# GIN layer then basis-decomposed relational graph convolution with sorted edge aggregation

A Trainium2 kernel in raw Bass, and a series of changes to it. Each change is traced through the code, then its result is given.

The vector engine ranks the edges into buckets of two node tiles. One-hot matmuls on the tensor engine then scatter the edge codes into PSUM banks 6 and 7, for three sorts in turn. `read_sorted` and `decode` turn those sums into row numbers and keys, the sync engine stages the rows, and the GpSimd queue gathers them. In `add_up` the tensor engine multiplies gathered rows by `node_hot` selectors into banks 0 to 6, partly interleaved with the batches of the next sort. A dense phase applies the MLP, the normalisation and the relation weights, and stores the result for the third aggregation. Counting semaphores order the engines: `batch_used` starts at 2 for the two sort buffers, and `nhot_used` starts at `RING[0]` = 40 and counts finished chunks.

## The inputs

The reference program's inputs, by name, type and shape:

~~~text
x: float32 [3125, 128]
src: int32 [50000]
dst: int32 [50000]
edge_type_16: int32 [50000]
L0_gnn_eps: float32 [1]
L0_gnn_W1: float32 [128, 128]
L0_gnn_b1: float32 [128]
L0_gnn_W2: float32 [128, 128]
L0_gnn_b2: float32 [128]
L1_gnn_bases: float32 [8, 128, 128]
L1_gnn_coefficients: float32 [16, 8]
L1_gnn_w_self: float32 [128, 128]
~~~

## The kernel

This version passes the check below.

~~~python
import numpy as np
import concourse.bass as bass
from concourse import mybir
from contextlib import ExitStack
F32 = mybir.dt.float32
F16 = mybir.dt.float16
BF16 = mybir.dt.bfloat16
I32 = mybir.dt.int32
ALU = mybir.AluOpType
ACT = mybir.ActivationFunctionType
AX = mybir.AxisListType
N_NODES, N_EDGES, D, N_REL, N_BASES = 3125, 50000, 128, 16, 8
P = 128
TILES = 25
NP = N_NODES // TILES
DIV_MUL, DIV_SHIFT = 5243, 17
BUCKETS = -(-TILES // 2)
WIDE = 2 * NP
EC = 400
EP = N_EDGES // EC
SORTS = [(0, 0, 144, 8, 5), (0, 144, 256, 11, 4), (1, 0, 400, 4, 6)]
COLS = [cols for _, _, cols, _, _ in SORTS]
GROUP = [group for *_, group, _ in SORTS]
GROUPS = [groups for *_, groups in SORTS]
RING = [a * b for a, b in zip(GROUP, GROUPS)]
MOST = [(EP * cols + BUCKETS * (P - 1)) // P for cols in COLS]
ROUNDS = [-(-most // ring) for most, ring in zip(MOST, RING)]
CHUNKS = [rounds * ring for rounds, ring in zip(ROUNDS, RING)]
CHUNKS_BEFORE = [sum(CHUNKS[:s]) for s in range(3)]
COLS_BEFORE = [sum(COLS[:s]) for s in range(3)]
WIDEST = max(CHUNKS)
HOTS = [10, 11, 12]
assert all(ring % hots == 0 for ring, hots in zip(RING, HOTS))
GROW = [-(-group // 4) * 4 for group in GROUP]
BATCH = 8
BATCH_BUFS = 2
BESIDE_ROUNDS = [0, 3, 5]
PER_ROUND = [0] + [COLS[s] // (BATCH * BESIDE_ROUNDS[s]) // BATCH_BUFS * BATCH_BUFS for s in (1, 2)]
AHEAD = [COLS[s] // BATCH - BESIDE_ROUNDS[s] * PER_ROUND[s] for s in range(3)]
BATCHES_BEFORE = [c // BATCH for c in COLS_BEFORE]
assert all(n % BATCH_BUFS == 0 for n in PER_ROUND) and all(c % BATCH == 0 for c in COLS)
BIG = 1000.0
BANK = 512
BT = BANK // D
NBANK = -(-TILES // BT)
SPLIT = 112
EPS = 1e-5
BASES_FIRST = 6
Z_LAG = 6
def build(nc, x, src, dst, etype, eps, W1, b1, W2, b2, bases, coef, w_self, out):
    ctx = ExitStack()
    with ctx:
        def sb(name, shape, dt):
            return ctx.enter_context(nc.sbuf_tensor(name, shape, dt))
        def sem(name):
            return ctx.enter_context(nc.semaphore(name))
        h_table = nc.dram_tensor("h_table", [N_NODES, D], F32).ap()
        z_table = nc.dram_tensor("z_table", [N_NODES * N_REL, D], F32).ap()
        iota_i = sb("iota_i", [P, BANK], I32)
        pidx_i = sb("pidx_i", [P, 4], I32)
        iota_f = sb("iota_f", [P, BANK], F32)
        iota_h = sb("iota_h", [P, BANK], F16)
        iota_run = sb("iota_run", [P, P, BATCH], F16)
        pidx = sb("pidx", [P, 4], F32)
        ident = sb("ident", [P, P], F32)
        before = sb("before", [P, P], F32)
        ones = sb("ones", [P, P], F32)
        zeros_h = sb("zeros_h", [P, P], F16)
        w1_sb = sb("w1_sb", [D, D], F32)
        w2_sb = sb("w2_sb", [D, D], F32)
        ws_sb = sb("ws_sb", [D, D], F32)
        wsT = sb("wsT", [D, D], F32)
        b1_sb = sb("b1_sb", [D, 1], F32)
        b2_sb = sb("b2_sb", [NP, 1, D], F32)
        eps1 = sb("eps1", [P, 1], F32)
        coef_sb = sb("coef_sb", [P, N_REL * N_BASES], F32)
        bases_sb = sb("bases_sb", [D, N_BASES, D], F32)
        w_rel = sb("w_rel", [D, N_REL, D], F32)
        ends_i = [sb("dst_i", [EP, EC], I32), sb("src_i", [EP, EC], I32)]
        dst_i, src_i = ends_i
        type_i = sb("type_i", [EP, EC], I32)
        t0 = sb("t0", [EP, EC], I32)
        t1 = sb("t1", [EP, EC], I32)
        low_i = sb("low_i", [EP, EC], I32)
        bucket_h = sb("bucket_h", [EP, EC], F16)
        row_i = sb("row_i", [EP, EC], I32)
        scratch = sb("scratch", [P, BUCKETS * EC // 2], F32)
        member_flat = scratch[0:EP, :].bitcast(BF16)
        s0, s1, s2 = (scratch[:, i * WIDEST:(i + 1) * WIDEST].bitcast(I32) for i in range(3))
        pad_f = scratch[:, 3 * WIDEST:4 * WIDEST]
        spare = sb("spare", [P, 8736], F32)
        pos_i = sb("pos_i", [EP, EC], I32)
        chunk_f = [sb(f"chunk_f{l}", [EP, EC], F32) for l in range(2)]
        place_h = [sb(f"place_h{l}", [EP, EC], F16) for l in range(2)]
        code_a = [sb(f"code_a{l}", [EP, EC], F16) for l in range(2)]
        code_b = [sb(f"code_b{l}", [EP, EC], F32) for l in range(2)]
        count = sb("count", [EP, BUCKETS], F32)
        lower = sb("lower", [EP, BUCKETS], F32)
        adjust = sb("adjust", [EP, BUCKETS], F32)
        need_i = sb("need_i", [P, BUCKETS], I32)
        need_f = sb("need_f", [P, BUCKETS], F32)
        upto = sb("upto", [P, BUCKETS], F32)
        le_scr = sb("le_scr", [P, BUCKETS], F32)
        tile_of = sb("tile_of", [P, 4], F32)
        tile_off = [sb(f"tile_off{s}", [1, ROUNDS[s] * GROUPS[s], GROW[s]], I32) for s in range(3)]
        chunk_hot = sb("chunk_hot", [EP, BATCH_BUFS, BATCH, WIDEST], F16)
        place_hot = sb("place_hot", [EP, BATCH_BUFS, P, BATCH], F16)
        place_val_a = sb("place_val_a", [EP, BATCH_BUFS, P, BATCH], F16)
        place_val_b = sb("place_val_b", [EP, BATCH_BUFS, BATCH, P], F16)
        row_of = [sb(f"row_of{s}", [P, CHUNKS[s]], I32) for s in range(3)]
        key_of = [sb(f"key_of{s}", [P, CHUNKS[s]], F32) for s in range(3)]
        row_stage = sb("row_stage", [P, max(GROUPS), max(GROUP)], I32)
        gathered = sb("gathered", [P, max(RING), D], F32)
        node_hot = sb("node_hot", [P, max(HOTS), WIDE], F32)
        x_sb = sb("x_sb", [NP, TILES, D], F32)
        h_sb = sb("h_sb", [NP, TILES, D], F32)
        stats = sb("stats", [NP, TILES, 6], F32)
        mv = sb("mv", [NP, TILES, 2], F32)
        sd = sb("sd", [NP, TILES], F32)
        rstd = sb("rstd", [NP, TILES], F32)
        row_sum = sb("row_sum", [NP, TILES], F32)
        square_sum = sb("square_sum", [NP, TILES], F32)
        neg_mean = sb("neg_mean", [NP, TILES, 1], F32)
        rstd0 = sb("rstd0", [NP, TILES, 1], F32)
        epsc = sb("epsc", [P, 1], F32)
        w_part = gathered[:, 0:N_REL, :]
        z_stage = spare[0:NP, 0:4 * 1024].rearrange("p (s n) -> p s n", s=4)
        h2T = spare[:, 4096:4096 + TILES * NP]
        featT = spare[:, 7224:7724]
        hidT = spare[:, 7724:8224]
        y_sum = spare[0:NP, 8224:8224 + BT * D].rearrange("p (t d) -> p t d", d=D)
        ps = ctx.enter_context(nc.psum_tensor("ps", [P, 8, BANK], F32))
        psf = ps[:, :, :].rearrange("p b c -> p (b c)")
        LASTB = NBANK - 1
        USED = (TILES - BT * LASTB) * D
        pre_ps = ps[0:EP, 7, 448:448 + BUCKETS]
        tot_ps = ps[:, 7, 480:480 + BUCKETS]
        room = BANK - USED
        sort_regions = []
        for w in CHUNKS:
            parts = [(0, 0, w, ps[:, 7, 0:w]), (1, 0, min(w, room), ps[:, LASTB, USED:USED + min(w, room)])]
            if w > room:
                parts.append((1, room, w, ps[:, 7, w:w + w - room]))
            sort_regions.append(parts)
        ld_edge, ld_type, ld_x, ld_w, ld_c = sem("ld_edge"), sem("ld_type"), sem("ld_x"), sem("ld_w"), sem("ld_c")
        iota_done = sem("iota_done")
        consts_done = sem("consts_done")
        v = sem("v")
        a = sem("a")
        count_ready = sem("count_ready")
        prefix_done = sem("prefix_done")
        tileof_ready = sem("tileof_ready")
        tilerow_done = sem("tilerow_done")
        toff_ready = sem("toff_ready")
        place_ready = sem("place_ready")
        batch_ready = sem("batch_ready")
        val_ready = sem("val_ready")
        batch_used = sem("batch_used")
        sorted_read = sem("sorted_read")
        decoded = sem("decoded")
        staged = [[sem(f"staged{l}_{g}") for g in range(GROUPS[l])] for l in range(3)]
        begun = sem("begun")
        got = [[sem(f"got{l}_{g}") for g in range(GROUPS[l])] for l in range(3)]
        nhot_ready = sem("nhot_ready")
        nhot_used = sem("nhot_used")
        var_ready = sem("var_ready")
        sd_ready = sem("sd_ready")
        rstd0_ready = sem("rstd0_ready")
        centred = sem("centred")
        norm_ready = sem("norm_ready")
        h_ready = sem("h_ready")
        h_stored = sem("h_stored")
        rst_ready = sem("rst_ready")
        featT_ps = sem("featT_ps")
        featT_ready = sem("featT_ready")
        hid_ps = sem("hid_ps")
        hid_ready = sem("hid_ready")
        y_ps = sem("y_ps")
        y_used = sem("y_used")
        h2T_ps = sem("h2T_ps")
        h2T_ready = sem("h2T_ready")
        wsT_ps = sem("wsT_ps")
        wsT_ready = sem("wsT_ready")
        wrel_ready = sem("wrel_ready")
        z_ps = sem("z_ps")
        z_even, z_odd = sem("z_even"), sem("z_odd")
        z_stored = [sem(f"z_stored{s}") for s in range(4)]
        self_ps = sem("self_ps")
        self_used = sem("self_used")
        out_ready = sem("out_ready")
        out_stored = sem("out_stored")
        x_rows = x.rearrange("(p t) d -> p t d", t=TILES)
        h_rows = h_table.rearrange("(p t) d -> p t d", t=TILES)
        z_rows = z_table.rearrange("(p t r) d -> p t (r d)", t=TILES, r=N_REL)
        out_rows = out.rearrange("(p t) d -> p t d", t=TILES)
        PARTS = ((0, SPLIT), (SPLIT, NP))
        groups = [(BT * g, min(TILES, BT * (g + 1))) for g in range(NBANK)]
        def z_half(n):
            return psf[0:NP, (4 + 2 * (n % 2)) * BANK:(6 + 2 * (n % 2)) * BANK]
        def batches_ahead(engine, s, sort_batch, taken=0):
            buf = BATCHES_BEFORE[s] + taken
            turns = (AHEAD[s] - taken) // BATCH_BUFS
            if turns:
                with engine.Fori(0, turns) as r:
                    for b in range(BATCH_BUFS):
                        sort_batch(s, r * BATCH_BUFS + (taken + b), (buf + b) % BATCH_BUFS)
            for b in range(taken + turns * BATCH_BUFS, AHEAD[s]):
                sort_batch(s, b, (BATCHES_BEFORE[s] + b) % BATCH_BUFS)
        def rounds_beside(engine, s, group_work, sort_batch):
            if BESIDE_ROUNDS[s + 1]:
                with engine.Fori(0, BESIDE_ROUNDS[s + 1]) as r:
                    for g in range(GROUPS[s]):
                        for b in range(g * PER_ROUND[s + 1] // GROUPS[s], (g + 1) * PER_ROUND[s + 1] // GROUPS[s]):
                            sort_batch(s + 1, r * PER_ROUND[s + 1] + (AHEAD[s + 1] + b),
                                       (BATCHES_BEFORE[s + 1] + AHEAD[s + 1] + b) % BATCH_BUFS)
                        group_work(s, g, r)
        def rounds_rest(engine, s, group_work):
            beside = (BESIDE_ROUNDS + [0])[s + 1]
            if beside < ROUNDS[s]:
                with engine.Fori(beside, ROUNDS[s]) as r:
                    for g in range(GROUPS[s]):
                        group_work(s, g, r)
        block = ctx.enter_context(nc.Block())
        def stage_rows(sp, s):
            sp.wait_ge(decoded, s + 1)
            if s:
                for g in range(GROUPS[s]):
                    sp.wait_ge(nhot_used, CHUNKS_BEFORE[s] - RING[s - 1] + min((g + 1) * GROUP[s], RING[s - 1]) + RING[0])
                    sp.dma_start(row_stage[:, g, 0:GROUP[s]],
                                 row_of[s][:, g * GROUP[s]:(g + 1) * GROUP[s]]).then_inc(staged[s][g], 16)
            with nc.sync.Fori(min(s, 1), ROUNDS[s]) as r:
                for g in range(GROUPS[s]):
                    sp.wait_ge(nhot_used, r * RING[s] + (CHUNKS_BEFORE[s] + (g + 1) * GROUP[s] + RING[0] - RING[s]))
                    sp.dma_start(row_stage[:, g, 0:GROUP[s]],
                                 row_of[s][:, bass.ds(r * RING[s] + g * GROUP[s], GROUP[s])]).then_inc(staged[s][g], 16)
        @block.sync
        def _(sp):
            for t, d in ((dst_i, dst), (src_i, src)):
                sp.dma_start(t[:, :], d.rearrange("(p c) -> p c", c=EC)).then_inc(ld_edge, 16)
            for p0, p1 in PARTS:
                sp.dma_start(x_sb[p0:p1, :, :], x_rows[p0:p1, :, :]).then_inc(ld_x, 16)
            sp.dma_start(coef_sb[:, :], coef.rearrange("(o r) b -> o (r b)", o=1).to_broadcast([P, N_REL * N_BASES])).then_inc(ld_c, 16)
            sp.dma_start(bases_sb[:, :, :], bases.rearrange("b i o -> i b o")).then_inc(ld_c, 16)
            sp.dma_start(type_i[:, :], etype.rearrange("(p c) -> p c", c=EC)).then_inc(ld_type, 16)
            sp.dma_start(w1_sb[:, :], W1).then_inc(ld_w, 16)
            sp.dma_start(w2_sb[:, :], W2).then_inc(ld_w, 16)
            sp.dma_start(ws_sb[:, :], w_self).then_inc(ld_w, 16)
            sp.dma_start(b1_sb[:, :], b1.rearrange("(p o) -> p o", o=1)).then_inc(ld_w, 16)
            sp.dma_start(b2_sb[:, 0, :], b2.rearrange("(o d) -> o d", o=1).to_broadcast([NP, D])).then_inc(ld_w, 16)
            sp.dma_start(eps1[:, :], eps.rearrange("(o d) -> o d", o=1).to_broadcast([P, 1])).then_inc(ld_w, 16)
            sp.wait_ge(h_ready, 1)
            for p0, p1 in PARTS:
                sp.dma_start(h_rows[p0:p1, :, :], h_sb[p0:p1, :, :]).then_inc(h_stored, 16)
            stage_rows(sp, 0)
            stage_rows(sp, 1)
            for t in range(TILES):
                for half in range(2):
                    slot = (2 * t + half) % 4
                    if half == 0:
                        sp.wait_ge(z_even, t + 1)
                    else:
                        sp.wait_ge(z_odd, t + 1)
                    for p0, p1 in PARTS:
                        sp.dma_start(z_rows[p0:p1, t, half * 1024:(half + 1) * 1024],
                                     z_stage[p0:p1, slot, :]).then_inc(z_stored[slot], 16)
            stage_rows(sp, 2)
            for g in range(NBANK):
                sp.wait_ge(out_ready, g + 1)
                a0, a1 = groups[g]
                for p0, p1 in PARTS:
                    sp.dma_start(out_rows[p0:p1, a0:a1, :], x_sb[p0:p1, a0:a1, :]).then_inc(out_stored, 16)
            sp.wait_ge(out_stored, 32 * NBANK)
        @block.gpsimd
        def _(pool):
            pool.iota(iota_i[:, :], [[1, BANK]], base=0, channel_multiplier=0).then_inc(iota_done, 1)
            pool.iota(pidx_i[:, :], [[P, 4]], base=0, channel_multiplier=1).then_inc(iota_done, 1)
            def add_bases(b0, b1):
                for b in range(b0, b1):
                    base = bases_sb[:, b:b + 1, :].to_broadcast([D, N_REL, D])
                    share = coef_sb[:, :].rearrange("p (r b) -> p r b", b=N_BASES)[:, :, b:b + 1].to_broadcast([D, N_REL, D])
                    pool.tensor_tensor((w_part if b else w_rel)[:, :, :], base, share, ALU.mult).then_inc(wrel_ready, 1)
                    if b:
                        pool.wait_ge(wrel_ready, 2 * b)
                        pool.tensor_tensor(w_rel[:, :, :], w_rel[:, :, :], w_part[:, :, :], ALU.add).then_inc(wrel_ready, 1)
                        pool.wait_ge(wrel_ready, 2 * b + 1)
            pool.wait_ge(ld_c, 32)
            add_bases(0, 2)
            pool.wait_ge(rstd0_ready, 1)
            pool.tensor_tensor(h_sb[:, :, :], x_sb[:, :, :], neg_mean[:, :, :].to_broadcast([NP, TILES, D]),
                               ALU.add).then_inc(centred, 1)
            pool.wait_ge(centred, 1)
            pool.tensor_tensor(h_sb[:, :, :], h_sb[:, :, :], rstd0[:, :, :].to_broadcast([NP, TILES, D]),
                               ALU.mult).then_inc(centred, 1)
            pool.wait_ge(centred, 2)
            pool.tensor_scalar(h_sb[:, :, :], h_sb[:, :, :], 0.0, None, ALU.max).then_inc(h_ready, 1)
            add_bases(2, BASES_FIRST)
            for s in range(3):
                table = h_table if s < 2 else z_table
                if s == 2:
                    pool.wait_ge(nhot_used, RING[0] + CHUNKS_BEFORE[2])
                    add_bases(BASES_FIRST, N_BASES)
                    for q in range(3):
                        pool.wait_ge(z_stored[q], 32 * ((2 * TILES - q + 3) // 4))
                with nc.gpsimd.Fori(0, ROUNDS[s]) as r:
                    for g in range(GROUPS[s]):
                        if s < 2:
                            pool.wait_ge(h_stored, 32)
                        else:
                            pool.wait_ge(z_stored[3], 32 * ((2 * TILES - 3 + 3) // 4))
                        pool.wait_ge(staged[s][g], r * 16 + 16)
                        pool.sem_inc(begun, 1)
                        for i in range(GROUP[s]):
                            pool.indirect_dma_start(
                                gathered[:, g * GROUP[s] + i, :], None, table,
                                bass.IndirectOffsetOnAxis(ap=row_stage[:, g, i:i + 1], axis=0)).then_inc(got[s][g], 16)
        @block.scalar
        def _(act):
            done = 0
            def own(ins):
                nonlocal done
                ins.then_inc(a, 1)
                done += 1
                act.wait_ge(a, done)
            act.wait_ge(consts_done, 1)
            act.wait_ge(ld_x, 32)
            for t in range(TILES):
                last = nc.scalar.activation(h_sb[:, t, :], x_sb[:, t, :], ACT.Copy, accum_out=row_sum[:, t:t + 1])
            own(last)
            own(nc.scalar.activation(neg_mean[:, :, 0], row_sum[:, :], ACT.Copy, scale=-1.0 / D))
            for t in range(TILES):
                last = nc.scalar.activation(h_sb[:, t, :], x_sb[:, t, :], ACT.Square, bias=neg_mean[:, t, :],
                                            accum_out=square_sum[:, t:t + 1])
            own(last)
            nc.scalar.activation(sd[:, :], square_sum[:, :], ACT.Sqrt, bias=epsc[0:NP, :], scale=1.0 / D).then_inc(sd_ready, 1)
            def sort_batch(s, batch, buf):
                l, c0, *_ = SORTS[s]
                act.wait_ge(place_ready, batch + (BATCHES_BEFORE[s] + 1))
                for i in range(BATCH):
                    nc.scalar.activation(place_val_b[:, buf, i, :], place_hot[:, buf, :, i], ACT.Copy,
                                         scale=code_b[l][:, bass.ds(batch * BATCH + (c0 + i), 1)]).then_inc(val_ready, 1)
            batches_ahead(nc.scalar, 0, sort_batch)
            for s in (1, 2):
                batches_ahead(nc.scalar, s, sort_batch)
                with nc.scalar.Fori(0, BESIDE_ROUNDS[s]) as r:
                    for b in range(PER_ROUND[s]):
                        sort_batch(s, r * PER_ROUND[s] + (AHEAD[s] + b), (BATCHES_BEFORE[s] + AHEAD[s] + b) % BATCH_BUFS)
            for step in range(NBANK + Z_LAG):
                g = step - 1
                if 0 <= g < NBANK:
                    act.wait_ge(hid_ps, g + 1)
                    w = (groups[g][1] - groups[g][0]) * NP
                    nc.scalar.activation(hidT[:, 0:w], ps[:, 2, 0:w], ACT.Relu, bias=b1_sb[:, :]).then_inc(hid_ready, 1)
                g = step
                if 0 <= g < NBANK:
                    act.wait_ge(featT_ps, g + 1)
                    w = (groups[g][1] - groups[g][0]) * NP
                    nc.scalar.copy(featT[:, 0:w], ps[:, g % 2, 0:w]).then_inc(featT_ready, 1)
                g = step - 3
                if 0 <= g < NBANK:
                    a0, a1 = groups[g]
                    act.wait_ge(var_ready, g + 1)
                    nc.scalar.activation(sd[:, a0:a1], mv[:, a0:a1, 1], ACT.Sqrt, bias=epsc[0:NP, :]).then_inc(sd_ready, 1)
                g = step - 4
                if 0 <= g < NBANK:
                    a0, a1 = groups[g]
                    act.wait_ge(norm_ready, g + 1)
                    nc.scalar.activation(h_sb[:, a0:a1, :], h_sb[:, a0:a1, :], ACT.Relu).then_inc(h_ready, 1)
                g = step - 5
                if 0 <= g < NBANK:
                    a0, a1 = groups[g]
                    act.wait_ge(h2T_ps, g + 1)
                    nc.scalar.copy(h2T[:, a0 * NP:a1 * NP], ps[:, g % 2, 0:(a1 - a0) * NP]).then_inc(h2T_ready, 1)
                g = step - Z_LAG
                if 0 <= g < NBANK:
                    for t in range(*groups[g]):
                        n = 2 * t + 1
                        act.wait_ge(z_ps, n + 1)
                        if n >= 4:
                            act.wait_ge(z_stored[n % 4], 32 * (n // 4))
                        nc.scalar.copy(z_stage[:, n % 4, :], z_half(n)).then_inc(z_odd, 1)
        @block.vector
        def _(dve):
            done = 0
            def own(ins):
                nonlocal done
                ins.then_inc(v, 1)
                done += 1
                dve.wait_ge(v, done)
            V = nc.vector
            dve.wait_ge(iota_done, 2)
            V.tensor_copy(iota_f[:, :], iota_i[:, :])
            V.tensor_copy(iota_h[:, :], iota_i[:, :])
            V.memset(ones[:, :], 1.0)
            V.memset(zeros_h[:, :], 0.0)
            V.memset(epsc[:, :], EPS)
            for l in range(2):
                V.memset(place_h[l][:, :], 0.0)
                V.memset(code_a[l][:, :], 0.0)
            V.tensor_copy(iota_run[:, :, :],
                          iota_i[:, 0:P].rearrange("p (v o) -> p v o", o=1).to_broadcast([P, P, BATCH]))
            own(V.tensor_copy(pidx[:, :], pidx_i[:, :]))
            V.tensor_scalar(ident[:, :], iota_f[:, 0:P], pidx[:, 0:1], None, ALU.is_equal)
            V.tensor_scalar(before[:, :], iota_f[:, 0:P], pidx[:, 0:1], None, ALU.is_gt).then_inc(consts_done, 1)
            def norm(n, a0, a1):
                dve.wait_ge(sd_ready, n + 1)
                own(V.reciprocal(rstd[:, a0:a1], sd[:, a0:a1]))
                for t in range(a0, a1):
                    last = V.tensor_scalar(h_sb[:, t, :], x_sb[:, t, :], mv[:, t, 0:1], rstd[:, t:t + 1],
                                           ALU.subtract, ALU.mult)
                last.then_inc(norm_ready, 1)
            def mean_var(a0, a1):
                for t in range(a0, a1):
                    last = V.bn_stats(stats[:, t, :], x_sb[:, t, :])
                own(last)
                for t in range(a0, a1):
                    last = V.bn_aggr(mv[:, t, :], stats[:, t, :])
                last.then_inc(var_ready, 1)
            dve.wait_ge(ld_edge, 32)
            def rank_views(s):
                l, c0, cols, *_ = SORTS[s]
                cs = slice(c0, c0 + cols)
                row = (src_i if l == 0 else row_i)[:, cs]
                member_f = member_flat[:, 0:BUCKETS * cols]
                running_f = spare[0:EP, 0:BUCKETS * cols]
                return l, cs, row, low_i[:, cs], t0[:, cs], t1[:, cs], member_f, running_f
            def rank_count(s):
                l, cs, row, low, scr0, scr1, member_f, running_f = rank_views(s)
                cols = COLS[s]
                key = ends_i[l][:, cs]
                member = member_f.rearrange("p (b c) -> p b c", c=cols)
                running = running_f.rearrange("p (b c) -> p b c", c=cols)
                if l == 1:
                    dve.wait_ge(ld_type, 16)
                    own(V.scalar_tensor_tensor(row, dst_i[:, cs], float(N_REL), type_i[:, cs], ALU.mult, ALU.add))
                own(V.tensor_scalar(scr0, key, float(DIV_MUL), None, ALU.mult))
                own(V.tensor_scalar(low, scr0, DIV_SHIFT, None, ALU.logical_shift_right))
                own(V.scalar_tensor_tensor(scr0, low, -float(TILES), key, ALU.mult, ALU.add))
                V.tensor_scalar(scr1, scr0, 1, None, ALU.bitwise_and)
                own(V.tensor_scalar(scr0, scr0, 1, None, ALU.logical_shift_right))
                own(V.scalar_tensor_tensor(low, scr1, float(NP), low, ALU.mult, ALU.add))
                own(V.tensor_copy(bucket_h[:, cs], scr0))
                for b in range(BUCKETS):
                    last = V.tensor_scalar(member[:, b, :], bucket_h[:, cs], float(b), None, ALU.is_equal)
                own(last)
                own(V.tensor_tensor_scan(running_f, member_f, member_f, 0.0, ALU.add, ALU.bypass))
                V.tensor_copy(count[:, 0:1], running[:, 0, cols - 1:cols])
                V.tensor_tensor(count[:, 1:BUCKETS], running[:, 1:BUCKETS, cols - 1], running[:, 0:BUCKETS - 1, cols - 1],
                                ALU.subtract).then_inc(count_ready, 1)
                dve.wait_ge(prefix_done, s + 1)
                dve.wait_ge(count_ready, s + 1)
                V.tensor_copy(lower[:, :], pre_ps)
                own(V.tensor_scalar(need_i[:, :], tot_ps, float(P - 1), None, ALU.add))
                own(V.tensor_scalar(need_i[:, :], need_i[:, :], 7, None, ALU.logical_shift_right))
                own(V.tensor_copy(need_f[:, :], need_i[:, :]))
                own(V.tensor_tensor_scan(upto[:, :], need_f[:, :], need_f[:, :], 0.0, ALU.add, ALU.bypass))
                for q in range(4):
                    own(V.tensor_scalar(le_scr[:, :], upto[:, :], pidx[:, q:q + 1], 0.0, ALU.is_le, ALU.add,
                                        accum_out=tile_of[:, q:q + 1]))
                V.tensor_scalar(tile_of[:, :], tile_of[:, :], float(BUCKETS - 1), float(2 * D), ALU.min, ALU.mult).then_inc(tileof_ready, 1)
                own(V.tensor_tensor(need_f[:, :], upto[:, :], need_f[:, :], ALU.subtract))
                own(V.scalar_tensor_tensor(adjust[:, :], need_f[0:EP, :], float(P), lower[:, :], ALU.mult, ALU.add))
                own(V.scalar_tensor_tensor(adjust[:, :], adjust[:, :], -1.0, count[:, :], ALU.add, ALU.add))
                own(V.tensor_tensor(adjust[:, :], adjust[:, :], running[:, :, cols - 1], ALU.subtract))
                dve.wait_ge(tilerow_done, s + 1)
                V.tensor_copy(tile_off[s][:, :, 0:GROUP[s]],
                              ps[0:1, 7, 0:CHUNKS[s]].rearrange("p (g i) -> p g i", i=GROUP[s])).then_inc(toff_ready, 1)
            def rank_place(s):
                l, cs, row, low, scr0, scr1, member_f, running_f = rank_views(s)
                spot = pos_i[:, cs]
                member = member_f.rearrange("p (b c) -> p b c", c=COLS[s])
                running = running_f.rearrange("p (b c) -> p b c", c=COLS[s])
                for b in range(BUCKETS):
                    last = V.scalar_tensor_tensor(running[:, b, :], running[:, b, :], adjust[:, b:b + 1], member[:, b, :],
                                                  ALU.add, ALU.mult)
                own(last)
                own(V.tensor_reduce(chunk_f[l][:, cs], running.rearrange("p b c -> p c b"), AX.X, ALU.add))
                own(V.tensor_copy(spot, chunk_f[l][:, cs]))
                V.tensor_scalar(scr0, spot, 7, None, ALU.logical_shift_right)
                own(V.tensor_scalar(scr1, spot, P - 1, None, ALU.bitwise_and))
                V.tensor_copy(chunk_f[l][:, cs], scr0)
                own(V.tensor_copy(place_h[l][:, cs], scr1))
                V.tensor_scalar(scr0, row, 8, 4, ALU.logical_shift_right, ALU.logical_shift_left)
                own(V.tensor_scalar(scr1, low, 4, None, ALU.logical_shift_right))
                own(V.scalar_tensor_tensor(scr0, scr0, 1.0, scr1, ALU.add, ALU.add))
                own(V.tensor_scalar(scr1, scr0, 2048.0, -4096.0, ALU.is_gt, ALU.mult))
                own(V.tensor_tensor(code_a[l][:, cs], scr0, scr1, ALU.add))
                V.tensor_scalar(scr0, row, 255, 4, ALU.bitwise_and, ALU.logical_shift_left)
                own(V.tensor_scalar(scr1, low, 15, None, ALU.bitwise_and))
                own(V.scalar_tensor_tensor(code_b[l][:, cs], scr0, -2048.0, scr1, ALU.add, ALU.add))
            def sort_batch(s, batch, buf):
                l, c0, *_ = SORTS[s]
                dve.wait_ge(batch_used, batch + (BATCHES_BEFORE[s] + 1))
                run = bass.ds(batch * BATCH + c0, BATCH)
                V.tensor_tensor(place_hot[:, buf, :, :], iota_run[0:EP, :, :],
                                place_h[l][:, run].rearrange("p (o c) -> p o c", o=1).to_broadcast([EP, P, BATCH]),
                                ALU.is_equal).then_inc(place_ready, 1)
                for i in range(BATCH):
                    V.tensor_scalar(chunk_hot[:, buf, i, 0:CHUNKS[s]], iota_h[0:EP, 0:CHUNKS[s]],
                                    chunk_f[l][:, bass.ds(batch * BATCH + (c0 + i), 1)], None, ALU.is_equal)
                dve.wait_ge(place_ready, batch + (BATCHES_BEFORE[s] + 1))
                V.tensor_tensor(place_val_a[:, buf, :, :], place_hot[:, buf, :, :],
                                code_a[l][:, run].rearrange("p (o c) -> p o c", o=1).to_broadcast([EP, P, BATCH]),
                                ALU.mult).then_inc(batch_ready, 1)
            def read_sorted(s):
                dve.wait_ge(batch_used, BATCH_BUFS + BATCHES_BEFORE[s] + COLS[s] // BATCH)
                if s:
                    dve.wait_ge(nhot_used, RING[0] + CHUNKS_BEFORE[s - 1] + BESIDE_ROUNDS[s] * RING[s - 1])
                w = CHUNKS[s]
                pa = ps[:, 7, 0:w]
                V.tensor_scalar(s0[:, 0:w], pa, -1.0, None, ALU.add)
                V.tensor_scalar(s2[:, 0:w], pa, 0.0, 4096.0, ALU.is_lt, ALU.mult)
                last = V.tensor_scalar(pad_f[:, 0:w], pa, 0.0, BIG, ALU.is_equal, ALU.mult)
                for k, c0, c1, where in sort_regions[s]:
                    if k == 1:
                        last = V.tensor_scalar(s1[:, c0:c1], where, 2048.0, None, ALU.add)
                last.then_inc(sorted_read, 1)
                dve.wait_ge(sorted_read, s + 1)
                if s < 2:
                    V.memset(ps[:, LASTB, USED:BANK], 0.0)
            def decode(s):
                w = CHUNKS[s]
                own(V.tensor_tensor(s0[:, 0:w], s0[:, 0:w], s2[:, 0:w], ALU.add))
                own(V.tensor_scalar(s0[:, 0:w], s0[:, 0:w], 0.0, None, ALU.max))
                own(V.tensor_scalar(s2[:, 0:w], s0[:, 0:w], 4, 8, ALU.logical_shift_right, ALU.logical_shift_left))
                own(V.tensor_scalar(row_of[s][:, :], s1[:, 0:w], 4, None, ALU.logical_shift_right))
                V.tensor_tensor(row_of[s][:, :], row_of[s][:, :], s2[:, 0:w], ALU.add).then_inc(decoded, 1)
                dve.wait_ge(decoded, s + 1)
                own(V.tensor_scalar(s0[:, 0:w], s0[:, 0:w], 15, 4, ALU.bitwise_and, ALU.logical_shift_left))
                own(V.tensor_scalar(s1[:, 0:w], s1[:, 0:w], 15, None, ALU.bitwise_and))
                own(V.tensor_tensor(pad_f[:, 0:w], pad_f[:, 0:w], s0[:, 0:w], ALU.add))
                own(V.tensor_tensor(key_of[s][:, :], pad_f[:, 0:w], s1[:, 0:w], ALU.add))
            def node_hots(s, g, r):
                for i in range(GROUP[s]):
                    k = g * GROUP[s] + i
                    dve.wait_ge(nhot_used, r * RING[s] + (CHUNKS_BEFORE[s] + k + 1 + RING[0] - HOTS[s]))
                    V.tensor_scalar(node_hot[:, k % HOTS[s], :], iota_f[:, 0:WIDE], key_of[s][:, bass.ds(r * RING[s] + k, 1)],
                                    None, ALU.is_equal).then_inc(nhot_ready, 1)
            rank_count(0)
            rank_place(0)
            for b in range(BATCH_BUFS):
                sort_batch(0, b, b)
            dve.wait_ge(sd_ready, 1)
            V.reciprocal(rstd0[:, :, 0], sd[:, :]).then_inc(rstd0_ready, 1)
            batches_ahead(nc.vector, 0, sort_batch, BATCH_BUFS)
            read_sorted(0)
            decode(0)
            rank_count(1)
            for s in (1, 2):
                rank_place(s)
                batches_ahead(nc.vector, s, sort_batch)
                if s > 1:
                    dve.wait_ge(nhot_used, RING[0] + CHUNKS_BEFORE[s - 1])
                rounds_beside(nc.vector, s - 1, node_hots, sort_batch)
                read_sorted(s)
                decode(s)
                if s < 2:
                    rank_count(s + 1)
                rounds_rest(nc.vector, s - 1, node_hots)
            dve.wait_ge(ld_w, 96)
            own(V.tensor_scalar(eps1[:, :], eps1[:, :], 1.0, None, ALU.add))
            dve.wait_ge(nhot_used, RING[0] + CHUNKS_BEFORE[2])
            for g, (a0, a1) in enumerate(groups):
                V.scalar_tensor_tensor(h_sb[:, a0:a1, :], h_sb[:, a0:a1, :], eps1[0:NP, :],
                                       psf[0:NP, a0 * D:a1 * D].rearrange("p (t d) -> p t d", d=D),
                                       ALU.mult, ALU.add).then_inc(rst_ready, 1)
            for step in range(NBANK + Z_LAG):
                g = step - 2
                if 0 <= g < NBANK:
                    a0, a1 = groups[g]
                    y = y_sum[:, 0:a1 - a0, :]
                    dve.wait_ge(y_ps, g + 1)
                    V.tensor_tensor(y, ps[0:NP, 3, 0:(a1 - a0) * D].rearrange("p (t d) -> p t d", d=D),
                                    b2_sb[:, :, :].to_broadcast([NP, a1 - a0, D]), ALU.add).then_inc(y_used, 1)
                    dve.wait_ge(y_used, g + 1)
                    own(V.scalar_tensor_tensor(x_sb[:, a0:a1, :], y, 0.0, x_sb[:, a0:a1, :], ALU.max, ALU.add))
                    mean_var(a0, a1)
                g = step - 3
                if 0 <= g < NBANK:
                    norm(g + 1, *groups[g])
                g = step - Z_LAG
                if 0 <= g < NBANK:
                    for t in range(*groups[g]):
                        n = 2 * t
                        dve.wait_ge(z_ps, n + 1)
                        if n >= 4:
                            dve.wait_ge(z_stored[n % 4], 32 * (n // 4))
                        V.tensor_copy(z_stage[:, n % 4, :], z_half(n)).then_inc(z_even, 1)
            dve.wait_ge(wsT_ps, 1)
            V.tensor_copy(wsT[:, :], ps[:, 7, 0:D]).then_inc(wsT_ready, 1)
            for g, (a0, a1) in enumerate(groups):
                dve.wait_ge(self_ps, g + 1)
                V.tensor_tensor(x_sb[:, a0:a1, :], x_sb[:, a0:a1, :],
                                ps[0:NP, g, 0:(a1 - a0) * D].rearrange("p (t d) -> p t d", d=D), ALU.add).then_inc(self_used, 1)
            dve.wait_ge(self_used, NBANK)
            rounds_rest(nc.vector, 2, node_hots)
            dve.wait_ge(nhot_used, RING[0] + sum(CHUNKS))
            for g, (a0, a1) in enumerate(groups):
                V.tensor_tensor(x_sb[:, a0:a1, :], x_sb[:, a0:a1, :],
                                psf[0:NP, a0 * D:a1 * D].rearrange("p (t d) -> p t d", d=D), ALU.add).then_inc(out_ready, 1)
        @block.tensor
        def _(pe):
            T = nc.tensor
            pe.sem_inc(nhot_used, RING[0])
            pe.sem_inc(batch_used, BATCH_BUFS)
            pe.wait_ge(consts_done, 1)
            def zero_bank(b):
                return T.matmul(ps[:, b, :], zeros_h[:, :], iota_h[:, :], start=True, stop=False, skip_group_check=True)
            def rank_sums(l):
                pe.wait_ge(count_ready, l + 1)
                T.matmul(pre_ps, before[0:EP, 0:EP], count[:, :], start=True, stop=True)
                T.matmul(tot_ps, ones[0:EP, :], count[:, :], start=True, stop=True).then_inc(prefix_done, 1)
                pe.wait_ge(tileof_ready, l + 1)
                for q in range(-(-CHUNKS[l] // P)):
                    w = min(P, CHUNKS[l] - q * P)
                    last = T.matmul(ps[0:1, 7, q * P:q * P + w], tile_of[:, q:q + 1], ident[:, 0:w], start=True, stop=True)
                last.then_inc(tilerow_done, 1)
                pe.wait_ge(toff_ready, l + 1)
            def sort_batch(s, batch, buf):
                pe.wait_ge(batch_ready, batch + (BATCHES_BEFORE[s] + 1))
                for i in range(BATCH):
                    n = batch * BATCH + (COLS_BEFORE[s] + i + 1)
                    for k, c0, c1, where in sort_regions[s]:
                        if k:
                            pe.wait_ge(val_ready, n)
                        val = place_val_b[:, buf, i, :] if k else place_val_a[:, buf, :, i]
                        last = T.matmul(where, val, chunk_hot[:, buf, i, c0:c1], start=False, stop=False,
                                        skip_group_check=True)
                last.then_inc(batch_used, 1)
            def add_up(s, g, r):
                _, offs = nc.values_load_multi_w_load_instructions(
                    tile_off[s][0:1, bass.ds(r * GROUPS[s] + g, 1), 0:GROUP[s]].rearrange("p g i -> p (g i)"),
                    engines=[mybir.EngineType.PE], min_val=0, max_val=(BUCKETS - 1) * 2 * D,
                    skip_runtime_bounds_check_because="the row is cut to the last bucket")
                pe.wait_ge(got[s][g], r * (16 * GROUP[s]) + 16 * GROUP[s])
                for i in range(GROUP[s]):
                    k = g * GROUP[s] + i
                    pe.wait_ge(nhot_ready, r * RING[s] + (CHUNKS_BEFORE[s] + k + 1))
                    for half in range(2):
                        last = T.matmul(psf[0:NP, bass.ds(offs[i] + half * D, D)],
                                        node_hot[:, k % HOTS[s], half * NP:(half + 1) * NP], gathered[:, k, :],
                                        start=False, stop=False, skip_group_check=True)
                    last.then_inc(nhot_used, 1)
            rank_sums(0)
            for b in range(8):
                zero_bank(b)
            batches_ahead(nc.tensor, 0, sort_batch)
            pe.wait_ge(decoded, 1)
            rank_sums(1)
            zero_bank(7)
            for s in (1, 2):
                batches_ahead(nc.tensor, s, sort_batch)
                rounds_beside(nc.tensor, s - 1, add_up, sort_batch)
                pe.wait_ge(decoded, s + 1)
                if s < 2:
                    rank_sums(s + 1)
                    zero_bank(7)
                rounds_rest(nc.tensor, s - 1, add_up)
            pe.wait_ge(wrel_ready, 2 * N_BASES - 1)
            for step in range(NBANK + Z_LAG):
                g = step
                if 0 <= g < NBANK:
                    a0, a1 = groups[g]
                    pe.wait_ge(rst_ready, g + 1)
                    if g >= Z_LAG:
                        pe.wait_ge(h2T_ready, g - 5)
                    for t in range(a0, a1):
                        last = T.transpose(ps[:, g % 2, (t - a0) * NP:(t - a0 + 1) * NP], h_sb[:, t, :], ident[0:NP, 0:NP])
                    last.then_inc(featT_ps, 1)
                g = step - 2
                if 0 <= g < NBANK:
                    a0, a1 = groups[g]
                    pe.wait_ge(hid_ready, g + 1)
                    pe.wait_ge(rst_ready, min(NBANK, g + 4))
                    if g:
                        pe.wait_ge(y_used, g)
                    for t in range(a0, a1):
                        c = (t - a0) * D
                        last = T.matmul(ps[0:NP, 3, c:c + D], hidT[:, (t - a0) * NP:(t - a0 + 1) * NP], w2_sb[:, :],
                                        start=True, stop=True)
                    last.then_inc(y_ps, 1)
                g = step - 1
                if 0 <= g < NBANK:
                    w = (groups[g][1] - groups[g][0]) * NP
                    pe.wait_ge(rst_ready, min(NBANK, g + 3))
                    pe.wait_ge(ld_w, 96)
                    pe.wait_ge(featT_ready, g + 1)
                    if g:
                        pe.wait_ge(hid_ready, g)
                    T.matmul(ps[:, 2, 0:w], w1_sb[:, :], featT[:, 0:w], start=True, stop=True).then_inc(hid_ps, 1)
                g = step - 5
                if 0 <= g < NBANK:
                    a0, a1 = groups[g]
                    pe.wait_ge(h_ready, g + 2)
                    pe.wait_ge(featT_ready, min(NBANK, step))
                    if g >= 2:
                        pe.wait_ge(h2T_ready, g - 1)
                    for t in range(a0, a1):
                        last = T.transpose(ps[:, g % 2, (t - a0) * NP:(t - a0 + 1) * NP], h_sb[:, t, :], ident[0:NP, 0:NP])
                    last.then_inc(h2T_ps, 1)
                g = step - Z_LAG
                if 0 <= g < NBANK:
                    pe.wait_ge(h2T_ready, g + 1)
                    for t in range(*groups[g]):
                        for half in range(2):
                            if t:
                                pe.wait_ge(z_odd if half else z_even, t)
                            for q in range(2):
                                last = T.matmul(z_half(half)[:, q * BANK:(q + 1) * BANK], h2T[:, t * NP:(t + 1) * NP],
                                                w_rel[:, half * 8 + q * 4:half * 8 + q * 4 + 4, :], start=True, stop=True)
                            last.then_inc(z_ps, 1)
            pe.wait_ge(z_even, TILES)
            pe.wait_ge(z_odd, TILES)
            pe.wait_ge(ld_w, 96)
            T.transpose(ps[:, 7, 0:D], ws_sb[:, :], ident[:, :]).then_inc(wsT_ps, 1)
            pe.wait_ge(wsT_ready, 1)
            for g, (a0, a1) in enumerate(groups):
                for t in range(a0, a1):
                    last = T.matmul(ps[0:NP, g, (t - a0) * D:(t - a0 + 1) * D], h2T[:, t * NP:(t + 1) * NP], wsT[:, :],
                                    start=True, stop=True)
                last.then_inc(self_ps, 1)
            pe.wait_ge(self_used, NBANK)
            for b in range(NBANK):
                zero_bank(b)
            rounds_rest(nc.tensor, 2, add_up)
_INS = ["x", "src", "dst", "edge_type_16", "L0_gnn_eps", "L0_gnn_W1", "L0_gnn_b1", "L0_gnn_W2", "L0_gnn_b2",
        "L1_gnn_bases", "L1_gnn_coefficients", "L1_gnn_w_self"]
def kernel(**inputs):
    import concourse.bacc as _bacc
    from concourse.bass_utils import run_bass_kernel_spmd as _run
    nc = _bacc.Bacc("TRN2", target_bir_lowering=False, num_devices=1)
    arrays, args = {}, []
    for name in _INS:
        a = np.ascontiguousarray(inputs[name])
        arrays[f"in_{name}"] = a
        args.append(nc.dram_tensor(f"in_{name}", a.shape, mybir.dt.from_np(a.dtype), kind="ExternalInput").ap())
    out = nc.dram_tensor("out", (N_NODES, D), F32, kind="ExternalOutput").ap()
    build(nc, *args, out)
    r = _run(nc, [arrays], core_ids=[0])
    return r.results[0]["out"]
~~~

## The check

Each version is built for the chip and then run in the instruction-level simulator with its race detector on. The run must end, and the outputs must be finite and agree with the reference within bounds. A version can fail by a data race (a PSUM bank conflict among them), a semaphore race, a deadlock, NaN or inf, wrong values, a read of memory that it has not written, or a refusal by the build. The simulator fills memory that was never written with NaN and refuses most reads of bytes that still belong to an earlier tile.

## Change 1, to the kernel above

~~~diff
--- before.py
+++ after.py
@@ -34,7 +34,7 @@
 GROW = [-(-group // 4) * 4 for group in GROUP]
 BATCH = 8
 BATCH_BUFS = 2
-BESIDE_ROUNDS = [0, 3, 5]
+BESIDE_ROUNDS = [0, 3, 6]
 PER_ROUND = [0] + [COLS[s] // (BATCH * BESIDE_ROUNDS[s]) // BATCH_BUFS * BATCH_BUFS for s in (1, 2)]
 AHEAD = [COLS[s] // BATCH - BESIDE_ROUNDS[s] * PER_ROUND[s] for s in range(3)]
 BATCHES_BEFORE = [c // BATCH for c in COLS_BEFORE]
@@ -210,10 +210,10 @@
             if BESIDE_ROUNDS[s + 1]:
                 with engine.Fori(0, BESIDE_ROUNDS[s + 1]) as r:
                     for g in range(GROUPS[s]):
+                        group_work(s, g, r)
                         for b in range(g * PER_ROUND[s + 1] // GROUPS[s], (g + 1) * PER_ROUND[s + 1] // GROUPS[s]):
                             sort_batch(s + 1, r * PER_ROUND[s + 1] + (AHEAD[s + 1] + b),
                                        (BATCHES_BEFORE[s + 1] + AHEAD[s + 1] + b) % BATCH_BUFS)
-                        group_work(s, g, r)
         def rounds_rest(engine, s, group_work):
             beside = (BESIDE_ROUNDS + [0])[s + 1]
             if beside < ROUNDS[s]:
@@ -553,9 +553,9 @@
                 rounds_beside(nc.vector, s - 1, node_hots, sort_batch)
                 read_sorted(s)
                 decode(s)
+                rounds_rest(nc.vector, s - 1, node_hots)
                 if s < 2:
                     rank_count(s + 1)
-                rounds_rest(nc.vector, s - 1, node_hots)
             dve.wait_ge(ld_w, 96)
             own(V.tensor_scalar(eps1[:, :], eps1[:, :], 1.0, None, ALU.add))
             dve.wait_ge(nhot_used, RING[0] + CHUNKS_BEFORE[2])
@@ -651,10 +651,10 @@
                 batches_ahead(nc.tensor, s, sort_batch)
                 rounds_beside(nc.tensor, s - 1, add_up, sort_batch)
                 pe.wait_ge(decoded, s + 1)
+                rounds_rest(nc.tensor, s - 1, add_up)
                 if s < 2:
                     rank_sums(s + 1)
                     zero_bank(7)
-                rounds_rest(nc.tensor, s - 1, add_up)
             pe.wait_ge(wrel_ready, 2 * N_BASES - 1)
             for step in range(NBANK + Z_LAG):
                 g = step
~~~

The change raises BESIDE_ROUNDS[2] to 6, puts group_work ahead of the sort batches in rounds_beside, and runs rounds_rest before rank_count and rank_sums. Two things are to be checked: whether every engine still takes the batches of each sort in one order with matching chunk_hot and place_val buffers, and whether read_sorted's nhot_used wait still covers every add_up on bank LASTB issued before it.

`PER_ROUND` is [0, 10, 8] and `AHEAD` is [18, 2, 2]. Sort 1 takes batches 0–1 and then `r * 10 + 2` to `r * 10 + 11`, two per group over five groups. Sort 2 takes 0–1 and then `r * 8 + 2` to `r * 8 + 9`, two per group over four. The scalar loop uses the same formulas. Every offset and `BATCHES_BEFORE` = [0, 18, 50] is even, so the buffer is the batch's parity on all three engines. Vector and tensor share `rounds_beside`, so both run `group_work` first.

`read_sorted(1)` waits for 40 + 3 * 40 = 160, which is the initial 40 plus the three rounds of `add_up` queued before it. Round four stands behind `pe.wait_ge(decoded, s + 1)`, so it cannot touch bank 6 early. `read_sorted(2)` waits for 40 + 160 + 6 * 44 = 464. That is every chunk of sorts 0 and 1, since `rounds_rest(0)` precedes `rank_sums(2)` and `rounds_rest(1)` has no trips. `rank_count(2)` and `rank_sums(2)` both follow the same forty chunks, so neither engine waits for work queued behind its own wait.

Verdict: it passes the check.

Result: the version passed the check.

## Change 2, on top of change 1

~~~diff
--- before.py
+++ after.py
@@ -35,10 +35,11 @@
 BATCH = 8
 BATCH_BUFS = 2
 BESIDE_ROUNDS = [0, 3, 6]
+BETWEEN = [0, 0, 3]
 PER_ROUND = [0] + [COLS[s] // (BATCH * BESIDE_ROUNDS[s]) // BATCH_BUFS * BATCH_BUFS for s in (1, 2)]
-AHEAD = [COLS[s] // BATCH - BESIDE_ROUNDS[s] * PER_ROUND[s] for s in range(3)]
+ALONE = [COLS[s] // BATCH - BESIDE_ROUNDS[s] * PER_ROUND[s] for s in range(3)]
 BATCHES_BEFORE = [c // BATCH for c in COLS_BEFORE]
-assert all(n % BATCH_BUFS == 0 for n in PER_ROUND) and all(c % BATCH == 0 for c in COLS)
+assert all(n % BATCH_BUFS == 0 for n in PER_ROUND + ALONE[1:]) and all(c % BATCH == 0 for c in COLS)
 BIG = 1000.0
 BANK = 512
 BT = BANK // D
@@ -197,23 +198,30 @@
         groups = [(BT * g, min(TILES, BT * (g + 1))) for g in range(NBANK)]
         def z_half(n):
             return psf[0:NP, (4 + 2 * (n % 2)) * BANK:(6 + 2 * (n % 2)) * BANK]
-        def batches_ahead(engine, s, sort_batch, taken=0):
-            buf = BATCHES_BEFORE[s] + taken
-            turns = (AHEAD[s] - taken) // BATCH_BUFS
+        def batches_alone(engine, s, sort_batch, taken=0):
+            first = BETWEEN[s] * PER_ROUND[s] + taken
+            last = BETWEEN[s] * PER_ROUND[s] + ALONE[s]
+            turns = (last - first) // BATCH_BUFS
             if turns:
                 with engine.Fori(0, turns) as r:
                     for b in range(BATCH_BUFS):
-                        sort_batch(s, r * BATCH_BUFS + (taken + b), (buf + b) % BATCH_BUFS)
-            for b in range(taken + turns * BATCH_BUFS, AHEAD[s]):
+                        sort_batch(s, r * BATCH_BUFS + (first + b), (BATCHES_BEFORE[s] + first + b) % BATCH_BUFS)
+            for b in range(first + turns * BATCH_BUFS, last):
                 sort_batch(s, b, (BATCHES_BEFORE[s] + b) % BATCH_BUFS)
         def rounds_beside(engine, s, group_work, sort_batch):
-            if BESIDE_ROUNDS[s + 1]:
-                with engine.Fori(0, BESIDE_ROUNDS[s + 1]) as r:
+            between = BETWEEN[s + 1]
+            for r0, r1, taken in ((0, between, 0), (between, BESIDE_ROUNDS[s + 1], ALONE[s + 1])):
+                if taken:
+                    batches_alone(engine, s + 1, sort_batch)
+                if r0 == r1:
+                    continue
+                with engine.Fori(r0, r1) as r:
                     for g in range(GROUPS[s]):
                         group_work(s, g, r)
-                        for b in range(g * PER_ROUND[s + 1] // GROUPS[s], (g + 1) * PER_ROUND[s + 1] // GROUPS[s]):
-                            sort_batch(s + 1, r * PER_ROUND[s + 1] + (AHEAD[s + 1] + b),
-                                       (BATCHES_BEFORE[s + 1] + AHEAD[s + 1] + b) % BATCH_BUFS)
+                        share = [min(k, GROUPS[s] - 1) * PER_ROUND[s + 1] // (GROUPS[s] - 1) for k in (g, g + 1)]
+                        for b in range(*share):
+                            sort_batch(s + 1, r * PER_ROUND[s + 1] + (taken + b),
+                                       (BATCHES_BEFORE[s + 1] + taken + b) % BATCH_BUFS)
         def rounds_rest(engine, s, group_work):
             beside = (BESIDE_ROUNDS + [0])[s + 1]
             if beside < ROUNDS[s]:
@@ -338,12 +346,11 @@
                 for i in range(BATCH):
                     nc.scalar.activation(place_val_b[:, buf, i, :], place_hot[:, buf, :, i], ACT.Copy,
                                          scale=code_b[l][:, bass.ds(batch * BATCH + (c0 + i), 1)]).then_inc(val_ready, 1)
-            batches_ahead(nc.scalar, 0, sort_batch)
+            batches_alone(nc.scalar, 0, sort_batch)
             for s in (1, 2):
-                batches_ahead(nc.scalar, s, sort_batch)
-                with nc.scalar.Fori(0, BESIDE_ROUNDS[s]) as r:
-                    for b in range(PER_ROUND[s]):
-                        sort_batch(s, r * PER_ROUND[s] + (AHEAD[s] + b), (BATCHES_BEFORE[s] + AHEAD[s] + b) % BATCH_BUFS)
+                with nc.scalar.Fori(0, COLS[s] // BATCH // BATCH_BUFS) as r:
+                    for b in range(BATCH_BUFS):
+                        sort_batch(s, r * BATCH_BUFS + b, (BATCHES_BEFORE[s] + b) % BATCH_BUFS)
             for step in range(NBANK + Z_LAG):
                 g = step - 1
                 if 0 <= g < NBANK:
@@ -541,20 +548,19 @@
                 sort_batch(0, b, b)
             dve.wait_ge(sd_ready, 1)
             V.reciprocal(rstd0[:, :, 0], sd[:, :]).then_inc(rstd0_ready, 1)
-            batches_ahead(nc.vector, 0, sort_batch, BATCH_BUFS)
+            batches_alone(nc.vector, 0, sort_batch, BATCH_BUFS)
             read_sorted(0)
             decode(0)
             rank_count(1)
             for s in (1, 2):
                 rank_place(s)
-                batches_ahead(nc.vector, s, sort_batch)
                 if s > 1:
                     dve.wait_ge(nhot_used, RING[0] + CHUNKS_BEFORE[s - 1])
                 rounds_beside(nc.vector, s - 1, node_hots, sort_batch)
-                read_sorted(s)
-                decode(s)
-                rounds_rest(nc.vector, s - 1, node_hots)
                 if s < 2:
+                    read_sorted(s)
+                    decode(s)
+                    rounds_rest(nc.vector, s - 1, node_hots)
                     rank_count(s + 1)
             dve.wait_ge(ld_w, 96)
             own(V.tensor_scalar(eps1[:, :], eps1[:, :], 1.0, None, ALU.add))
@@ -563,7 +569,10 @@
                 V.scalar_tensor_tensor(h_sb[:, a0:a1, :], h_sb[:, a0:a1, :], eps1[0:NP, :],
                                        psf[0:NP, a0 * D:a1 * D].rearrange("p (t d) -> p t d", d=D),
                                        ALU.mult, ALU.add).then_inc(rst_ready, 1)
+            read_sorted(2)
             for step in range(NBANK + Z_LAG):
+                if step == Z_LAG + 1:
+                    decode(2)
                 g = step - 2
                 if 0 <= g < NBANK:
                     a0, a1 = groups[g]
@@ -643,16 +652,15 @@
             rank_sums(0)
             for b in range(8):
                 zero_bank(b)
-            batches_ahead(nc.tensor, 0, sort_batch)
+            batches_alone(nc.tensor, 0, sort_batch)
             pe.wait_ge(decoded, 1)
             rank_sums(1)
             zero_bank(7)
             for s in (1, 2):
-                batches_ahead(nc.tensor, s, sort_batch)
                 rounds_beside(nc.tensor, s - 1, add_up, sort_batch)
-                pe.wait_ge(decoded, s + 1)
-                rounds_rest(nc.tensor, s - 1, add_up)
                 if s < 2:
+                    pe.wait_ge(decoded, s + 1)
+                    rounds_rest(nc.tensor, s - 1, add_up)
                     rank_sums(s + 1)
                     zero_bank(7)
             pe.wait_ge(wrel_ready, 2 * N_BASES - 1)
@@ -700,6 +708,7 @@
                 g = step - Z_LAG
                 if 0 <= g < NBANK:
                     pe.wait_ge(h2T_ready, g + 1)
+                    pe.wait_ge(sorted_read, 3)
                     for t in range(*groups[g]):
                         for half in range(2):
                             if t:
~~~

The change places the ALONE batches of the last sort between its rounds, redistributes shares over groups, and moves read_sorted(2) and decode(2) into the dense phase. Two things are to be checked: whether batch indices and buffers on vector and tensor match the scalar engine's plain sequence, and whether the sorted_read wait keeps z_half matmuls off banks LASTB and 7 until read_sorted(2) has read them.

`ALONE` is [18, 2, 2] and `PER_ROUND` is [0, 10, 8]. Sort 1 takes batches 0–1, then `r * 10 + 2 + b`, with group shares 2, 3, 2, 3, 0. Sort 2 takes 0–23 in rounds 0–2, then 24–25 in `batches_alone`, then `r * 8 + 2 + b`, 26–49, in rounds 3–5, with shares 2, 3, 3, 0. The scalar loops count 0–31 and 0–49 straight through. Every base is even, so the buffer is the batch's parity on all three engines.

The last group takes no batch, so `nhot_used` reaches 40 + 160 + 264 = 464 on a matmul behind every sort batch. The vector engine waits for 464 before its `rst_ready` loop reads bank 6. `read_sorted(2)` then reads banks 6 and 7, and its last read raises `sorted_read` to 3. Through step 5 the dense matmuls write banks 0–3 only. At step 6 `pe.wait_ge(sorted_read, 3)` stands before the first `z_half` matmul. The 102 of `batch_used` that `read_sorted(2)` waits for is counted before the dense phase, so no circle forms. `decode(2)` finds `scratch` untouched.

Verdict: it passes the check.

Result: the version passed the check.

## Change 3, on top of change 2

~~~diff
--- before.py
+++ after.py
@@ -210,11 +210,12 @@
                 sort_batch(s, b, (BATCHES_BEFORE[s] + b) % BATCH_BUFS)
         def rounds_beside(engine, s, group_work, sort_batch):
             between = BETWEEN[s + 1]
-            for r0, r1, taken in ((0, between, 0), (between, BESIDE_ROUNDS[s + 1], ALONE[s + 1])):
-                if taken:
+            for r0, r1 in ((0, between), (between, BESIDE_ROUNDS[s + 1])):
+                if r0 == between:
                     batches_alone(engine, s + 1, sort_batch)
                 if r0 == r1:
                     continue
+                taken = ALONE[s + 1] if r0 == between else 0
                 with engine.Fori(r0, r1) as r:
                     for g in range(GROUPS[s]):
                         group_work(s, g, r)
~~~

The change makes rounds_beside call batches_alone when r0 equals between, and computes taken after the continue instead of unpacking it. Two things are to be checked: whether batches_alone is issued exactly once per sort for both values of between, and whether taken gives each range of rounds batch indices that continue the scalar engine's sequence.

`BETWEEN[1]` is 0, so for sort 1 the ranges are (0, 0) and (0, 3), and `r0 == between` holds for both. The call to `batches_alone` comes before `continue`, so the vector and tensor engines issue batches 0 and 1 twice. The scalar engine takes 0–31 once. For sort 2 `between` is 3 and only (3, 6) matches, which gives one call.

On the vector engine the second pass starts with `sort_batch(1, 0, 0)`, waiting for `batch_used` of 0 + 18 + 1 = 19. `read_sorted(0)` already waited for 2 + 18 = 20, so nothing holds it. It rewrites `place_hot` buffer 0 while the scalar engine's activations for batch 0 of sort 1 may still be reading that buffer. The known count covers scalar reads only through sort 0, so this is a data race.

`taken` itself is right: 2 for (0, 3), then 0 and 2 for sort 2. A second fault is that the tensor engine adds batches 0 and 1 twice with `start=False`. Those sums are read only in `read_sorted(1)`, after the unordered write.

Verdict: it fails with a data race.

Result: the version failed with a data race.

~~~text
RaceCondition: Single-core race (core 0)
WRITE(place_hot) without proper synchronization with prior op READ(place_hot) which is Activation instruction #197, but this WRITE is only synchronized with Activation instructions through #196.
Prior Instruction I-1076 : ACT Activation out=[dt.float16@place_val_b_set:[[2048, 125], [1, 128]]] in=[dt.float16@place_hot_set:[[2048, 125], [8, 128]], 0, dt.float32@code_b0_set:R[Activation_tmp_1074][[400, 125], [1, 1]], 0] func=ActivationFunctionType.Copy  update:S[val_ready]++1
Current Instruction I-1914 : DVE TensorTensor wait:S[batch_used]>=19 out=[dt.float16@place_hot_set:[[2048, 125], [1, 1024]]] in=[dt.float16@iota_run_set:[[1024, 125], [1, 1024]], dt.float16@place_h0_set+144:[[400, 125], [0, 128], [1, 8]]] op=AluOpType.is_equal  update:S[place_ready]++1
~~~

## Change 4, on top of change 1

~~~diff
--- before.py
+++ after.py
@@ -487,6 +487,9 @@
                 V.tensor_scalar(scr0, row, 255, 4, ALU.bitwise_and, ALU.logical_shift_left)
                 own(V.tensor_scalar(scr1, low, 15, None, ALU.bitwise_and))
                 own(V.scalar_tensor_tensor(code_b[l][:, cs], scr0, -2048.0, scr1, ALU.add, ALU.add))
+                dve.wait_ge(tilerow_done, s + 1)
+                V.tensor_copy(tile_off[s][:, :, 0:GROUP[s]],
+                              ps[0:1, 7, 0:CHUNKS[s]].rearrange("p (g i) -> p g i", i=GROUP[s])).then_inc(toff_ready, 1)
             def sort_batch(s, batch, buf):
                 l, c0, *_ = SORTS[s]
                 dve.wait_ge(batch_used, batch + (BATCHES_BEFORE[s] + 1))
@@ -503,8 +506,7 @@
                                 ALU.mult).then_inc(batch_ready, 1)
             def read_sorted(s):
                 dve.wait_ge(batch_used, BATCH_BUFS + BATCHES_BEFORE[s] + COLS[s] // BATCH)
-                if s:
-                    dve.wait_ge(nhot_used, RING[0] + CHUNKS_BEFORE[s - 1] + BESIDE_ROUNDS[s] * RING[s - 1])
+                dve.wait_ge(nhot_used, RING[0] + CHUNKS_BEFORE[s])
                 w = CHUNKS[s]
                 pa = ps[:, 7, 0:w]
                 V.tensor_scalar(s0[:, 0:w], pa, -1.0, None, ALU.add)
~~~

The change adds to the end of rank_place a tilerow_done wait and a tile_off copy incrementing toff_ready, and gives read_sorted an nhot_used threshold of RING[0] + CHUNKS_BEFORE[s]. Two things are to be checked: whether bank 7 still holds the tile row, untouched by zero_bank(7), when rank_place copies it, and whether add_up work queued before each read_sorted can reach that threshold.

`rank_count(0)` still holds its own copy of the tile row, which raises `toff_ready` to 1. That releases the tensor engine from `rank_sums(0)` into eight `zero_bank` matmuls, the last on bank 7. The vector engine meanwhile runs `rank_place(0)`, and its new copy reads `ps[0:1, 7, 0:CHUNKS[s]]`. The wait before it is for `tilerow_done` of 1, already met by the two row matmuls, and it says nothing about the eight that follow.

So a tensor write and a vector read meet on bank 7, partitions 0–31, with no order between them. The Trainium skill's page "PSUM — Partial Sum Buffer" says such a pair collides, since the hardware does not arbitrate. Where `zero_bank(7)` comes first, the copy also puts zeros into `tile_off[0]`.

The threshold holds a second fault. `read_sorted(1)` asks for 40 + 160 = 200, but only three rounds of `add_up(0)`, which bring the count to 160, precede it. Round four waits for `decoded` of 2, which follows `read_sorted(1)`: a deadlock. `rank_place(0)` comes before any sort batch, so the bank conflict is met first.

Verdict: it fails with a data race.

Result: the version failed with a data race.

~~~text
PsumBankConflict: PSUM bank conflict (core 0): DVE READ(ps) and the earlier PE WRITE(ps) both use PSUM bank 7, partitions 0-31, and nothing orders them: the earlier instruction is PE instruction #12 and engine DVE is only synchronized with PE instructions through #4. Two engines may not access one 2048-byte PSUM bank within the same 32-partition quadrant at the same time, reads included and whether or not their bytes overlap (here partitions 0-127 on PE and 0-0 on DVE): the bank is one single-ported RAM per partition and the hardware does not arbitrate. On trn2 the NEFF runs to completion and NRT reports TRAINIUM_NC_ERROR_TYPE_PSUM_COLLISION (NRT_EXEC_COMPLETED_WITH_ERR, code 1004), a colliding read can return corrupted data and a colliding Activation or DVE write is mostly dropped; measured for every pairing of a PE write, an Activation read or write and a DVE read or write in one block, clean across quadrants and across banks. Order the two with a semaphore wait, or put them on different banks. (neuron-cc's scheduler fences such pairs, in a pass concourse does not run; Tile serializes the accesses to each PSUM bank.)
[cut]
~~~

## Change 5, to the kernel above

~~~diff
--- before.py
+++ after.py
@@ -548,8 +548,6 @@
             for s in (1, 2):
                 rank_place(s)
                 batches_ahead(nc.vector, s, sort_batch)
-                if s > 1:
-                    dve.wait_ge(nhot_used, RING[0] + CHUNKS_BEFORE[s - 1])
                 rounds_beside(nc.vector, s - 1, node_hots, sort_batch)
                 read_sorted(s)
                 decode(s)
~~~

The change removes the vector engine's nhot_used wait that preceded rounds_beside when s is 2. Two things are to be checked: whether the nhot_used wait in node_hots(1) alone covers the last reader of each node_hot slot when the modulus goes from HOTS[0] to HOTS[1], and whether the batch_used waits in sort_batch(2) order the first node_hots(1) after the add_up matmuls of rounds_rest(0).

`node_hots(0)` uses slot `k % 10`. In its last round, chunks `k` = 30 to 39 are the final readers of slots 0 to 9, and slot 0 is free once `nhot_used` reaches 40 + 120 + 31 = 191. `node_hots(1)` uses slot `k % 11`, and its first wait is for 160 + 0 + 1 + 40 - 11 = 190. That covers `add_up(0)` only through `k` = 29. For slots 0 to 9 the wait is 190 + `k` where 191 + `k` is needed, one chunk short.

`AHEAD[2]` is 0 and the first group of `rounds_beside` takes two batches of sort 2, so the waits before the first `node_hots(1)` are `batch_used` of 51 and 52. The tensor engine reaches 52 with the initial 2 and the 50 batches of sorts 0 and 1, all issued before `rounds_rest(0)`. The wait for 53 belongs to the second group, after `node_hots(1)` has written slots 0 to 10.

Nothing orders the write of `node_hot` slot 0 after the matmuls for `k` = 30 of the last round that read it: a data race.

Verdict: it fails with a data race.

Result: the version failed with a data race.

~~~text
RaceCondition: Single-core race (core 0)
WRITE(node_hot) without proper synchronization with prior op READ(node_hot) which is PE instruction #1126, but this WRITE is only synchronized with PE instructions through #1125.
Prior Instruction I-7899 :  PE Matmult out=[dt.float32@ps_set:R[PE_tmp_7897][[4096, 125], [1, 128]]] in=[dt.float32@gathered_set+3840:[[5632, 128], [1, 128]], dt.float32@node_hot_set:[[3000, 128], [1, 125]]] start_tensor_calc=False stop_tensor_calc=False tile_size=(128, 128) tile_position=(0, 0) 
[cut]
~~~

## Change 6, on top of change 1

~~~diff
--- before.py
+++ after.py
@@ -34,7 +34,7 @@
 GROW = [-(-group // 4) * 4 for group in GROUP]
 BATCH = 8
 BATCH_BUFS = 2
-BESIDE_ROUNDS = [0, 3, 6]
+BESIDE_ROUNDS = [0, 4, 6]
 PER_ROUND = [0] + [COLS[s] // (BATCH * BESIDE_ROUNDS[s]) // BATCH_BUFS * BATCH_BUFS for s in (1, 2)]
 AHEAD = [COLS[s] // BATCH - BESIDE_ROUNDS[s] * PER_ROUND[s] for s in range(3)]
 BATCHES_BEFORE = [c // BATCH for c in COLS_BEFORE]
~~~

The change raises BESIDE_ROUNDS[1] from 3 to 4, which alters PER_ROUND[1] and AHEAD[1] and the rounds left for rounds_rest. Two things are to be checked: whether the uneven shares per group keep batch indices and buffers equal on the vector, scalar and tensor engines, and whether the nhot_used threshold in read_sorted(1) is reached by the add_up calls issued before it.

`PER_ROUND[1]` is 256 // 32 = 8 and `AHEAD[1]` is 32 - 32 = 0, so `batches_ahead` issues nothing for sort 1. Over five groups `g * 8 // 5` runs 0, 1, 3, 4, 6, 8, giving shares 1, 2, 1, 2, 2. On vector and tensor the index is `r * 8 + b` with `b` rising from 0 to 7 across the groups. The scalar loop issues the same `r * 8 + b`. The buffer is `(18 + b) % 2`, the parity of the index on every engine, because 8 and 18 are even. Four rounds give 32 batches, as `COLS[1]` asks.

`read_sorted(1)` now waits for 40 + 0 + 4 * 40 = 200. The tensor engine runs four full rounds of `add_up(0)`, 160 chunks, inside `rounds_beside`, before `pe.wait_ge(decoded, s + 1)`. The vector engine issues the matching 160 `node_hots` before `read_sorted(1)`. So 200 is reached, with no `add_up(0)` left to touch bank 6. `rounds_rest(0)` has no trips, since 4 equals `ROUNDS[0]`. `read_sorted(2)` waits for 40 + 160 + 264 = 464, again every chunk issued.

Verdict: it passes the check.

Result: the version passed the check.

## Change 7, to the kernel above

~~~diff
--- before.py
+++ after.py
@@ -563,7 +563,10 @@
                 V.scalar_tensor_tensor(h_sb[:, a0:a1, :], h_sb[:, a0:a1, :], eps1[0:NP, :],
                                        psf[0:NP, a0 * D:a1 * D].rearrange("p (t d) -> p t d", d=D),
                                        ALU.mult, ALU.add).then_inc(rst_ready, 1)
+            read_sorted(2)
             for step in range(NBANK + Z_LAG):
+                if step == Z_LAG + 1:
+                    decode(2)
                 g = step - 2
                 if 0 <= g < NBANK:
                     a0, a1 = groups[g]
~~~

The change adds a read_sorted(2) call after the rst_ready loop and a decode(2) call at step Z_LAG + 1, keeping the earlier calls. Two things are to be checked: whether banks 7 and LASTB still hold the sort's sums until the added read_sorted(2) finishes, and whether the added decode(2) finishes row_of[2] before stage_rows(2) reads it, given the existing sorted_read and decoded thresholds.

After the earlier `read_sorted(2)`, `add_up(1)` runs its last round. In bank 6 its highest columns, 128–255, belong to the absent tile 25, whose selectors are zero, so the sums stand. The vector engine waits for `nhot_used` of 464 before the `rst_ready` loop, so those matmuls are finished. Dense steps 0–5 write banks 0–3, and banks 6 and 7 are first written at step 6. There the tensor engine is behind `pe.wait_ge(h_ready, g + 2)` of step 5. That count follows `norm_ready` from vector step 3, queued after the added `read_sorted(2)`. The Trainium skill's page "PSUM — Partial Sum Buffer" calls the VectorE queue strict FIFO, so the reads come first.

The added `read_sorted(2)` finds its `sorted_read` wait for 3 already met, but the `own` waits of vector steps 2 to 6 stand between its writes to `scratch` and `decode(2)`. The added `decode(2)` raises `decoded` to 4, and `stage_rows(2)` waits only for 3, already met. But the sync engine reaches `stage_rows(2)` after its `z_rows` loop, whose last even wait is `z_even` of 25. The vector engine signals that at step 12, while `decode(2)` stands at step 7 of the same queue. It rewrites `row_of[2]` and `key_of[2]` with the same values before anyone reads them.

Verdict: it passes the check.

Result: the version passed the check.
